# A change to a kernel

A Trainium2 kernel in raw Bass. Each change is traced through the code before it is run; then its result is given, and at the end why.

## The inputs

From the reference program:

~~~python
kernel_name = 'mk_adaln_d1_jaxref_r8_9651f8'
~~~

The reference program's inputs, by name, type and shape:

~~~text
L0_attn_x: float32 [16, 256, 128]
L0_attn_Wq: float32 [128, 128]
L0_attn_bq: float32 [128]
L0_attn_Wk: float32 [128, 128]
L0_attn_bk: float32 [128]
L0_attn_Wv: float32 [128, 128]
L0_attn_bv: float32 [128]
L0_attn_Wo: float32 [128, 128]
L0_attn_bo: float32 [128]
L0_attn_W1: float32 [128, 512]
L0_attn_b1: float32 [512]
L0_attn_W2: float32 [512, 128]
L0_attn_b2: float32 [128]
L0_attn_g1: float32 [128]
L0_attn_beta1: float32 [128]
L0_attn_g2: float32 [128]
L0_attn_beta2: float32 [128]
L0_ffn_W_r: float32 [128, 128]
L0_ffn_W_k: float32 [128, 128]
L0_ffn_W_v: float32 [128, 128]
L0_ffn_mu_r: float32 [128]
L0_ffn_mu_k: float32 [128]
L0_c: float32 [16, 128]
L0_wmod: float32 [128, 768]
~~~

## The kernel

This version passes the check below. Parts that the changes do not touch are left out, as marked.

~~~python
from contextlib import ExitStack
import numpy as np
import concourse.bass as bass
from concourse import mybir
F32 = mybir.dt.float32
BF16 = mybir.dt.bfloat16
ALU = mybir.AluOpType
ACT = mybir.ActivationFunctionType
S, L, D = 16, 256, 128
NC = L // 128
H, DH = 16, 8
# ... lines 12 to 20 stand in the diff
        def sb(name, shape, dt=F32):
            return ctx.enter_context(nc.sbuf_tensor(name, shape, dt))
        def sem(name):
            return ctx.enter_context(nc.semaphore(name))
        banks = [ctx.enter_context(nc.psum_tensor(f"bank{i}", [128, 512], F32)) for i in range(8)]
        kqvo = sb("kqvo", [128, 4, D])
        wk, wq, wv, wo = (kqvo[:, i, :] for i in range(4))
        w12 = sb("w12", [128, 2, FF * 128])
# ... lines 29 to 42 stand in the diff
        silu2 = sb("silu2", [128, S])
        siluT = sb("siluT", [128, S])
        modT = sb("modT", [128, KINDS, S])
        row_in = sb("row_in", [S, 3, D])
        gate_sign = sb("gate_sign", [S, 2, D])
        gate_pos = sb("gate_pos", [S, 2, D])
        gate_size = sb("gate_size", [S, 2, D])
# ... lines 50 to 60 stand in the diff
        n1 = [sb(f"n1_{p}", [128, NC, D]) for p in range(2)]
# ... lines 62 to 68 stand in the diff
        ksum = a_sb[:, D:D + 1]
        kv_raw = sb("kv_raw", [128, D])
        kvs = sb("kvs", [128, D + H])
        den = sb("den", [128, NC, H])
        rden = sb("rden", [128, NC, H])
        att = sb("att", [128, NC, D])
        attT = sb("attT", [128, L])
        ny = sb("ny", [128, NC, D])
        x1T = sb("x1T", [128, L])
        hid = sb("hid", [128, FF, L])
# ... lines 79 to 82 left out
        keepT = sb("keepT", [128, 2, L])
        mixT = sb("mixT", [128, 2, L])
        tanh_r = sb("tanh_r", [128, NC, D])
        relu_k = sb("relu_k", [128, L])
        ksqT = sb("ksqT", [128, L])
        wv_gate = sb("wv_gate", [128, D])
        prod = sb("prod", [128, NC, D])
        out_sb = sb("out_sb", [128, NC, D])
        NORMS = ("n1", "ny", "z", "n3")
        stats = {n: sb(f"stats_{n}", [128, NC, 6]) for n in NORMS}
        mv = {n: sb(f"mv_{n}", [128, NC, 2]) for n in NORMS}
# ... lines 94 to 100 stand in the diff
        gm_in = [sem(f"gm_in{p}") for p in range(2)]
# ... lines 102 to 108 stand in the diff
         kk_mm, kv_mm) = map(sem, ("hT_mm u_mm x1T_mm v_mm k_mm q_mm attT_mm w1a_mm w1b_mm h2T_mm y_mm aks_mm "
                                   "z_mm r_mm kk_mm kv_mm").split())
        (hT_ok, x1T_ok, expk_ok, expq_ok, attT_ok, hida_ok, hidb_ok, keep_ok, a_ok, tanh_ok, reluk_ok, ksq_ok) = map(
            sem, ("hT_ok x1T_ok expk_ok expq_ok attT_ok hida_ok hidb_ok keep_ok a_ok tanh_ok reluk_ok "
                 "ksq_ok").split())
        (n1_ok, ny_ok, n3_ok, k_ok, q_ok, wvm_ok, kvr_ok, den_ok, rden_ok, att_ok, z1_ok, x2_ok, mix_ok,
         prod_ok) = map(sem, ("n1_ok ny_ok n3_ok k_ok q_ok wvm_ok kvr_ok den_ok rden_ok att_ok z1_ok x2_ok mix_ok "
# ... lines 116 to 122 stand in the diff
        out_dram = out.rearrange("s (c p) d -> s p c d", p=128)
        def chunked(bank):
            return bank[:, 0:NC * D].rearrange("p (c d) -> p c d", c=NC)
        def steps(eng, step):
            for t in range(STEPS_DEEP + 1):
                step(0, t)
            with eng.Fori(STEPS_DEEP // 2, S // 2 - 1) as j:
                for off in (1, 2):
                    step(j, off)
            for t in range(S - 1, S + STEPS_DEEP):
                step(0, t)
        def live(j, off):
            return not isinstance(j, int) or 0 <= off < S
        def draining(j, off):
            return isinstance(j, int) and off >= S
        def hidden_bank(j, off):
            return banks[3] if draining(j, off) else banks[6]
        def need(eng, signal, count, most=S):
            if isinstance(count, int):
                count = min(count, most)
                if count <= 0:
                    return
            eng.wait_ge(signal, count)
        block = ctx.enter_context(nc.Block())
# ... lines 147 to 155 stand in the diff
            sp.dma_start(scratch["bv"], bv_rows[:, :]).then_inc(bv_stored, 16)
            sp.wait_ge(bv_stored, 16)
            def load_bv(j, off):
                if not live(j, off):
                    return
                s, p = 2 * j + off, off % 2
                need(sp, kvr_ok, s - 1)
                sp.dma_start(bv_row[p][:, :], scratch["bv"][bass.ds(s, 1), :].broadcast_to([128, D])).then_inc(bv_in[p], 16)
            def load_gm(j, off):
# ... lines 165 to 167 left out
                need(sp, wvg_ok, s - 1)
                sp.dma_start(gm_rows[p][:, :, :],
                             scratch["rows"][bass.ds(s, 1), :, :].broadcast_to([128, 3, D])).then_inc(gm_in[p], 16)
            def store(j, off):
# ... lines 172 to 174 left out
                need(sp, out_ok, s + 1)
                sp.dma_start(out_dram[bass.ds(s, 1), :, :, :].squeeze(0), out_sb[:, :, :]).then_inc(stored, 16)
            load_bv(0, 0)
            load_bv(0, 1)
            sp.wait_ge(gate_ok, 4)
            sp.dma_start(scratch["rows"], mod_rows[:, :, :]).then_inc(rows_stored, 16)
            sp.wait_ge(rows_stored, 16)
            def step(j, off):
                if not isinstance(j, int) or off > 0:
                    load_bv(j, off + 1)
                load_gm(j, off - 2)
                store(j, off - 4)
            steps(sp, step)
            sp.wait_ge(stored, 16 * S)
# ... lines 189 to 204 stand in the diff
            def step(j, off):
                t = 2 * j + off
                sa, sb_, sd, sc = t, t - 1, t - 2, t - 4
                if live(j, off):
# ... lines 209 to 219 stand in the diff
                    if isinstance(j, int) and sc == 0:
                        act.wait_ge(shift_cols, 2)
                    nc.scalar.activation(keepT[:, :, 0:1], modT[:, FIRST:FIRST + 2, bass.ds(sc, 1)], ACT.Copy)
                    for i in range(2):
                        last = nc.scalar.activation(keepT[:, i, 1:L], banks[2][:, 0:L - 1], ACT.Identity,
                                                    scale=mod_col(KEEP + i, sc), bias=mod_col(SB, sc))
                    last.then_inc(keep_ok, 1)
# ... lines 227 to 241 stand in the diff
                    nc.scalar.activation(attT[:, :], banks[0][:, 0:L], ACT.Copy).then_inc(attT_ok, 1)
                if live(j, off - 2):
# ... lines 244 to 250 stand in the diff
                    nc.scalar.activation(a_sb[:, :], banks[3][:, 0:D + 1], ACT.Copy).then_inc(a_ok, 1)
                if live(j, off - 4):
                    need(act, kk_mm, sc + 1)
                    nc.scalar.activation(relu_k[:, :], banks[2][:, 0:L], ACT.Relu).then_inc(reluk_ok, 1)
                    need(act, reluk_ok, sc + 1)
                    nc.scalar.activation(ksqT[:, :], relu_k[:, :], ACT.Square).then_inc(ksq_ok, 1)
                    need(act, prod_ok, sc)
                    need(act, r_mm, sc + 1)
                    nc.scalar.activation(tanh_r[:, :, :], chunked(banks[4]), ACT.Tanh, scale=0.5).then_inc(tanh_ok, 1)
            steps(act, step)
        @block.gpsimd
        def _(pool):
            nc.gpsimd.memset(ident[:, :], 0.0).then_inc(const_pool, 1)
            nc.gpsimd.memset(headmask[:, :, :], 1.0).then_inc(const_pool, 1)
            pool.wait_ge(const_pool, 2)
            nc.gpsimd.affine_select(out=ident[:, :], in_=ident[:, :], compare_op=ALU.not_equal, fill=1.0, base=0,
# ... lines 267 to 272 left out
            pool.dma_start(row_in[:, :, :], a["rows"].rearrange("(a k) d -> a k d", a=1).broadcast_to([S, 3, D])).then_inc(row_loaded, 16)
            pool.wait_ge(const_dve, 5)
            def norm_scale(name, count):
                need(pool, mv_ok[name], count)
                nc.gpsimd.tensor_tensor(vare[name][:, :], mv[name][:, :, 1], eps[:, :], ALU.add).then_inc(vare_ok[name], 1)
                need(pool, vare_ok[name], count)
                nc.gpsimd.tensor_tensor(rstd[name][:, :], vare[name][:, :], power[:, :], ALU.pow).then_inc(rstd_ok[name], 1)
            norm_scale("n1", 1)
            def step(j, off):
                t = 2 * j + off
                sa, sb_, sd, sp_, sc = t, t - 1, t - 2, t - 3, t - 4
                if live(j, off + 1):
                    norm_scale("n1", sa + 2)
                if live(j, off - 4):
                    need(pool, v_mm, sc)
                    if isinstance(j, int) and sc == 0:
# ... lines 289 to 294 stand in the diff
                    need(pool, a_ok, sa + 1)
                    nc.gpsimd.tensor_tensor(kvs[:, D:D + H], headmask[:, :, 0], ksum.broadcast_to([128, H]),
                                            ALU.mult).then_inc(s16_ok, 1)
                if live(j, off - 1):
                    norm_scale("ny", sb_ + 1)
                if live(j, off):
                    need(pool, kvr_ok, sa + 1)
                    nc.gpsimd.tensor_tensor(kvs[:, 0:D], kv_raw[:, :], headmask[:, :, :].rearrange("p h d -> p (h d)"),
                                            ALU.mult).then_inc(kv_ok, 1)
                if live(j, off - 2):
                    need(pool, x2_ok, sd)
                    need(pool, gm_in[off % 2], 16 * (j + (off - 2) // 2 + 1), 16 * S)
                    nc.gpsimd.tensor_tensor(xb[:, :, :], x_all[:, bass.ds(NC * sd, NC), :],
                                            gm_rows[off % 2][:, GB_ROW:GB_ROW + 1, :].broadcast_to([128, NC, D]),
                                            ALU.add).then_inc(xb_ok, 1)
                    norm_scale("z", sd + 1)
                if live(j, off - 4):
                    need(pool, stored, 16 * sc, 16 * S)
                    need(pool, prod_ok, sc + 1)
                    nc.gpsimd.tensor_tensor(out_sb[:, :, :], x2[off % 2][:, :, :], prod[:, :, :],
                                            ALU.add).then_inc(out_ok, 1)
            steps(pool, step)
        @block.vector
        def _(dve):
            nc.vector.memset(ones[:, :], 1.0).then_inc(const_dve, 1)
            nc.vector.memset(neg1[:, :], -1.0).then_inc(const_dve, 1)
            nc.vector.memset(ones3[:, :], 1.0).then_inc(const_dve, 1)
            nc.vector.memset(eps[:, :], EPS_LN).then_inc(const_dve, 1)
            nc.vector.memset(power[:, :], -0.5).then_inc(const_dve, 1)
            def norm_stats(name, source):
                for c in range(NC):
                    ins = nc.vector.bn_stats(stats[name][:, c, :], source(c))
# ... lines 327 to 332 left out
                    ins = nc.vector.bn_aggr(mv[name][:, c, :], stats[name][:, c, :])
                ins.then_inc(mv_ok[name], 1)
            def normalise(name, dest, source, count, signal):
                need(dve, rstd_ok[name], count)
                for c in range(NC):
                    last = nc.vector.tensor_scalar(dest[:, c, :], source(c), mv[name][:, c, 0:1], rstd[name][:, c:c + 1],
                                                   ALU.subtract, ALU.mult)
# ... lines 340 to 346 stand in the diff
                nc.vector.scalar_tensor_tensor(gate_size[:, :, :], raw, -1.0, gate_pos[:, :, :], ALU.mult,
                                               ALU.max).then_inc(gate_ok, 1)
                dve.wait_ge(gate_ok, 2)
                nc.vector.scalar_tensor_tensor(gates[:, :, :], gate_sign[:, :, :], -1.0, gate_size[:, :, :], ALU.add,
                                               ALU.mult).then_inc(gate_ok, 1)
                dve.wait_ge(gate_ok, 3)
                nc.vector.tensor_tensor(mod_rows[:, G_ROW, :], gates[:, 0, :], row_in[:, 0, :], ALU.mult)
                nc.vector.tensor_tensor(mod_rows[:, GB_ROW, :], gates[:, 0, :], row_in[:, 1, :], ALU.mult)
                nc.vector.tensor_scalar(mod_rows[:, GATE_ROW, :], gates[:, 1, :], 0.5, None, ALU.mult).then_inc(gate_ok, 1)
            def x_chunk(j, off):
                return lambda c: x_all[:, bass.ds(NC * (2 * j + off) + c, 1), :].squeeze(1)
            dve.wait_ge(x_in[0], 16)
            norm_stats("n1", x_chunk(0, 0))
            norm_mv("n1", 1)
            dve.wait_ge(tanh_c_ok, 1)
            nc.vector.scalar_tensor_tensor(silu2[:, :], tanh_c[:, :], 1.0, cols[:, 0:S], ALU.add, ALU.mult).then_inc(silu_ok, 1)
            dve.wait_ge(silu_ok, 1)
            nc.vector.tensor_scalar(siluT[:, :], silu2[:, :], 0.5, None, ALU.mult).then_inc(silu_ok, 1)
# ... lines 365 to 396 stand in the diff
                dve.wait_ge(shift_cols, 1)
                nc.vector.tensor_tensor(modT[:, KEEP:KEEP + 2, :], modT[:, CB:CB + 1, :].broadcast_to([128, 2, S]),
                                        modT[:, MOVE:MOVE + 2, :], ALU.subtract).then_inc(shift_cols, 1)
            def step_end(j, off):
                t = 2 * j + off
                sd, sc = t - 2, t - 4
                z = chunked(banks[6])
                if live(j, off - 2):
                    need(dve, z_mm, sd + 1)
                    norm_stats("z", lambda c: z[:, c, :])
                if live(j, off - 4):
                    need(dve, tanh_ok, sc + 1)
                    need(dve, v_mm, sc + 1)
                    nc.vector.scalar_tensor_tensor(prod[:, :, :], tanh_r[:, :, :], 1.0, chunked(banks[5]), ALU.add,
                                                   ALU.mult).then_inc(prod_ok, 1)
                if live(j, off - 2):
                    norm_mv("z", sd + 1)
            def step(j, off):
                t = 2 * j + off
                sa, sb_, sd, sp_, sc = t, t - 1, t - 2, t - 3, t - 4
                u = banks[1][:, 0:NC * (D + H)].rearrange("p (c e) -> p c e", c=NC)
                y = chunked(banks[1])
                z = chunked(banks[6])
                x2_p = x2[(off - 3) % 2]
# ... lines 421 to 428 stand in the diff
                        last = nc.vector.scalar_tensor_tensor(mixT[:, i, :], banks[2][:, 0:L], modT[:, MOVE + i, bass.ds(sc, 1)],
                                                              keepT[:, i, :], ALU.mult, ALU.add)
                    last.then_inc(mix_ok, 1)
                def next_n1():
                    need(dve, aks_mm, sa)
                    normalise("n1", n1[(off + 1) % 2], x_chunk(j, off + 1), sa + 2, n1_ok)
                if live(j, off + 1):
                    if isinstance(j, int) and t in (0, 3):
                        dve.wait_ge(x_in[1 if t == 0 else 2], 16)
                    norm_stats("n1", x_chunk(j, off + 1))
                    need(dve, stats_ok["n1"], sa + 2)
                if live(j, off - 1):
                    need(dve, u_mm, sb_ + 1)
                    nc.vector.tensor_scalar(den[:, :, :], u[:, :, D:D + H], EPS_ATTN, None, ALU.add).then_inc(den_ok, 1)
                if live(j, off + 1):
                    norm_mv("n1")
                if live(j, off - 1):
                    need(dve, den_ok, sb_ + 1)
# ... lines 447 to 449 left out
                if live(j, off - 3):
                    need(dve, rstd_ok["z"], sp_ + 1)
                    for c in range(NC):
                        last = nc.vector.scalar_tensor_tensor(z1[:, c, :], z[:, c, :], mv["z"][:, c, 0:1],
                                                              gm_rows[(off - 3) % 2][:, G_ROW, :], ALU.subtract, ALU.mult)
                    last.then_inc(z1_ok, 1)
                if live(j, off - 1):
                    need(dve, rden_ok, sb_ + 1)
                    for c in range(NC):
                        last = nc.vector.tensor_tensor(att[:, c, :].rearrange("p (h d) -> p h d", h=H),
                                                       u[:, c, 0:D].rearrange("p (h d) -> p h d", h=H),
                                                       rden[:, c, :].unsqueeze(2).broadcast_to([128, H, DH]), ALU.mult)
                    last.then_inc(att_ok, 1)
                if live(j, off):
                    need(dve, expk_ok, sa + 1)
                    nc.vector.scalar_tensor_tensor(k_sb[:, :, :], exp_k[:, :, :], 1.0, chunked(banks[4]), ALU.min,
                                                   ALU.max).then_inc(k_ok, 1)
                if live(j, off - 3):
                    need(dve, xb_ok, sp_ + 1)
                    need(dve, out_ok, sp_ - 1)
                    need(dve, z1_ok, sp_ + 1)
                    for c in range(NC):
                        last = nc.vector.scalar_tensor_tensor(x2_p[:, c, :], z1[:, c, :], rstd["z"][:, c:c + 1],
                                                              xb[:, c, :], ALU.mult, ALU.add)
# ... lines 474 to 480 left out
                if isinstance(j, int) and t < 3:
# ... lines 482 to 484 left out
                if live(j, off - 1):
                    need(dve, y_mm, sb_ + 1)
                    norm_stats("ny", lambda c: y[:, c, :])
                if live(j, off) and not (isinstance(j, int) and t < 3):
                    q_elu()
                if live(j, off - 1):
                    norm_mv("ny", sb_ + 1)
                if live(j, off - 3):
                    need(dve, h2T_mm, sp_)
                    normalise("n3", n3, lambda c: x2_p[:, c, :], sp_ + 1, n3_ok)
                if live(j, off):
                    need(dve, a_ok, sa + 1)
                    need(dve, bv_in[off % 2], 16 * (j + off // 2 + 1), 16 * S)
                    need(dve, kv_mm, sa + 1)
                    nc.vector.scalar_tensor_tensor(kv_raw[:, :], bv_row[off % 2][:, :], ksum, banks[3][:, 0:D],
                                                   ALU.mult, ALU.add).then_inc(kvr_ok, 1)
# ... lines 501 to 507 stand in the diff
        @block.tensor
# ... lines 509 to 525 stand in the diff
                nc.tensor.matmul(banks[3][0:S, 0:D], modT[:, SA, :], wv, start=True, stop=True).then_inc(bv_mm, 1)
            def transpose_in(bank, tile, signal):
# ... lines 528 to 539 stand in the diff
                        last = nc.tensor.matmul(banks[6][:, c * D:(c + 1) * D], hid[:, f, c * 128:(c + 1) * 128], w2[:, f, :],
                                                start=False, stop=(f == FF - 1 and c == NC - 1))
                return last
            def mix_products(j, off):
                sc = 2 * j + off - 4
                if live(j, off - 4):
                    if isinstance(j, int) and sc == 0:
                        pe.wait_ge(mix_loaded, 16)
                    need(pe, mix_ok, sc + 1)
                    nc.tensor.matmul(banks[2][:, 0:L], wkT, mixT[:, 1, :], start=True, stop=True).then_inc(kk_mm, 1)
                    need(pe, k_ok, sc + 5)
                    for c in range(NC):
                        last = nc.tensor.matmul(banks[4][:, c * D:(c + 1) * D], mixT[:, 0, c * 128:(c + 1) * 128], wrT,
                                                start=True, stop=True)
                    last.then_inc(r_mm, 1)
            def step(j, off):
                t = 2 * j + off
                sa, sb_, sd, sc = t, t - 1, t - 2, t - 4
                if live(j, off):
                    need(pe, n1_ok, sa + 1)
                    need(pe, attT_ok, sa - 1)
# ... lines 561 to 567 stand in the diff
                    need(pe, hida_ok, sd)
                    transpose_in(banks[7], ny, x1T_mm)
                if live(j, off - 4):
                    need(pe, n3_ok, sc + 1)
                    need(pe, reluk_ok, sc)
                    transpose_in(banks[2], n3, h2T_mm)
                if live(j, off - 1):
                    need(pe, s16_ok, sb_ + 1)
                    need(pe, kv_ok, sb_ + 1)
                    need(pe, q_ok, sb_ + 1)
                    need(pe, ny_ok, sb_)
                    for c in range(NC):
                        last = nc.tensor.matmul(banks[1][:, c * (D + H):(c + 1) * (D + H)], qT[:, c * 128:(c + 1) * 128],
                                                kvs[:, :], start=True, stop=True)
                    last.then_inc(u_mm, 1)
                if live(j, off):
# ... lines 584 to 606 stand in the diff
                    else:
                        need(pe, z1_ok, sd)
                    for f in range(2):
                        last = nc.tensor.matmul(hidden_bank(j, off)[:, f * L:(f + 1) * L], w1[:, (2 + f) * 128:(3 + f) * 128],
                                                x1T[:, :], start=True, stop=True)
                    last.then_inc(w1b_mm, 1)
                if draining(j, off):
                    mix_products(j, off)
                if live(j, off - 1):
                    need(pe, att_ok, sb_ + 1)
                    need(pe, hT_ok, sb_ + 2)
                    transpose_in(banks[0], att, attT_mm)
                if live(j, off):
                    need(pe, k_ok, sa + 1)
                    need(pe, kvr_ok, sa)
# ... lines 622 to 648 stand in the diff
                    need(pe, a_ok, sa + 1)
                    need(pe, wvm_ok, sa + 1)
                    nc.tensor.matmul(banks[3][:, 0:D], a_sb[:, 0:D], wv_mod[:, :], start=True, stop=True).then_inc(kv_mm, 1)
                if live(j, off - 2):
                    feed_forward_out(0, 2)
                if live(j, off - 4):
                    need(pe, ksq_ok, sc + 1)
                    need(pe, wvg_ok, sc + 1)
                    need(pe, q_ok, sc + 5)
# ... lines 658 to 661 left out
                if live(j, off - 2):
                    feed_forward_out(2, FF).then_inc(z_mm, 1)
            steps(pe, step)
def kernel(**inputs):
    import concourse.bacc as bacc
    from concourse.bass_utils import run_bass_kernel_spmd
    nc = bacc.Bacc("TRN2", target_bir_lowering=False, num_devices=1)
    attn = {n: inputs[f"L0_attn_{n}"] for n in ("x", "Wq", "bq", "Wk", "bk", "Wv", "bv", "Wo", "bo", "W1", "b1", "W2", "b2",
                                               "g1", "beta1", "g2", "beta2")}
    ffn = {n: inputs[f"L0_ffn_{n}"] for n in ("W_r", "W_k", "W_v", "mu_r", "mu_k")}
    laid_out = {
# ... lines 673 to 684 stand in the diff
    for name, arr in laid_out.items():
        arr = np.ascontiguousarray(arr)
        arrays[f"in_{name}"] = arr
        aps[name] = nc.dram_tensor(f"in_{name}", arr.shape, mybir.dt.from_np(arr.dtype), kind="ExternalInput").ap()
    out = nc.dram_tensor("out", (S, L, D), F32, kind="ExternalOutput").ap()
    scratch = {"bv": nc.dram_tensor("bv_rows_dram", (S, D), F32, kind="Internal").ap(),
               "rows": nc.dram_tensor("mod_rows_dram", (S, 3, D), F32, kind="Internal").ap()}
# ... lines 692 to 694 left out
~~~

## The check

Each version is built for the chip and then run in the instruction-level simulator with its race detector on. The run must end, and the outputs must be finite and agree with the reference within bounds. A version can fail by a data race, a semaphore race, a deadlock, NaN or inf, wrong values, a read of memory that it has not written, or a refusal by the build. The simulator fills memory that was never written with NaN and refuses most reads of bytes that still belong to an earlier tile. The race detector takes semaphore waits and drains, with what follows from them, as order. Queue order serves between TensorE's matmuls and transposes, except in the row-tile case below; on another engine it does not order a compute instruction's write after an earlier compute instruction's read, whatever the distance. It also counts as data races, when nothing orders them, two engines on one PSUM bank and 32-partition quadrant, reads included; two matmuls from different row tiles of one tiling mode into one bank and quadrant; and two Pool instructions in which different Q7 cores both read or both write the same 16 partitions, the cores being counted from each operand's start partition. A wait on an engine's compute instruction covers its earlier compute instructions. Most reads of SBUF or PSUM bytes last written under another tensor's name are refused, padding included.

## Change 1, to the kernel above

~~~diff
--- before.py
+++ after.py
@@ -12,9 +12,10 @@
 FF = 4
 EPS_ATTN = 1e-6
 EPS_LN = 1e-5
-WARM = 7
+WARM = 6
 STEPS_DEEP = 4
-CA, CB, SA, SB, MOVE, KEEP, FIRST, KINDS = 0, 1, 2, 3, 4, 6, 8, 10
+G1, BETA1, MU, B1, BQ, B2, BO, COLS = (S + i for i in (0, 1, 2, 4, 8, 9, 10, 13))
+CA, CB, SA, SB, MOVE, KEEP, FIRST, SABO, KINDS = 0, 1, 2, 3, 4, 6, 8, 10, 11
 G_ROW, GB_ROW, GATE_ROW = range(3)
 def build(nc, a, out, scratch):
     with ExitStack() as ctx:
@@ -29,14 +30,17 @@
         w1, w2 = w12[:, 0, :], w12[:, 1, :].rearrange("p (f d) -> p f d", f=FF)
         mix_w = sb("mix_w", [128, 3, D])
         wrT, wkT, wvT = (mix_w[:, i, :] for i in range(3))
-        cols = sb("cols", [128, S + 8])
+        cols = sb("cols", [128, COLS])
         wmod = sb("wmod", [128, 6 * D])
         ident = sb("ident", [128, 128])
         ones = sb("ones", [128, 1])
         headmask = sb("headmask", [128, H, DH])
         power = sb("power", [128, NC])
         eps = sb("eps", [128, NC])
-        ones3 = sb("ones3", [3, L], BF16)
+        ones3 = sb("ones3", [3, 128], BF16)
+        bq_col = sb("bq_col", [128, 1])
+        b1_cols = sb("b1_cols", [128, FF])
+        beta1_b2 = sb("beta1_b2", [128, 1])
         neg1 = sb("neg1", [128, 1])
         table_load = sb("table_load", [128, 1])
         tanh_c = sb("tanh_c", [128, S])
@@ -50,11 +54,12 @@
         gates = sb("gates", [S, 2, D])
         mod_rows = sb("mod_rows", [S, 3, D])
         bv_rows = sb("bv_rows", [S, D])
-        bias3 = sb("bias3", [3, 4, D])
+        bias3 = sb("bias3", [3, D])
+        bias_k = sb("bias_k", [3, D])
         part_mask = sb("part_mask", [3, 2])
-        high = [sb(f"high{i}", [3, 4, D], BF16) for i in range(2)]
-        rest = sb("rest", [3, 4, D])
-        bias_parts = sb("bias_parts", [3, 4, D], BF16)
+        high = [sb(f"high{i}", [3, D], BF16) for i in range(2)]
+        rest = sb("rest", [3, D])
+        bias_parts = sb("bias_parts", [3, D], BF16)
         x_all = sb("x_all", [128, S * NC, D])
         bv_row = [sb(f"bv_row{p}", [128, D]) for p in range(2)]
         gm_rows = [sb(f"gm_rows{p}", [128, 3, D]) for p in range(2)]
@@ -62,7 +67,9 @@
         hT = [sb(f"hT{p}", [128, L]) for p in range(2)]
         exp_k = sb("exp_k", [128, NC, D])
         k_sb = sb("k_sb", [128, NC, D])
+        k_pair = sb("k_pair", [128, D])
         exp_q = sb("exp_q", [128, L])
+        relu_q = sb("relu_q", [128, L])
         qT = sb("qT", [128, L])
         a_sb = sb("a_sb", [128, D + 1])
         wv_mod = sb("wv_mod", [128, D])
@@ -94,7 +101,8 @@
         vare = {n: sb(f"vare_{n}", [128, NC]) for n in NORMS}
         rstd = {n: sb(f"rstd_{n}", [128, NC]) for n in NORMS}
         x_in = [sem(f"x_in{i}") for i in range(3)]
-        cols_loaded, wmod_loaded, kq_loaded = map(sem, ("cols_loaded", "wmod_loaded", "kq_loaded"))
+        cols_loaded, kq_loaded = sem("cols_loaded"), sem("kq_loaded")
+        wmod_loaded = [sem(f"wmod_loaded{i}") for i in range(2)]
         wvo_loaded, w12_loaded, mix_loaded = map(sem, ("wvo_loaded", "w12_loaded", "mix_loaded"))
         row_loaded, bias_loaded, bv_stored, rows_stored = map(sem, ("row_loaded", "bias_loaded", "bv_stored", "rows_stored"))
         bv_in = [sem(f"bv_in{p}") for p in range(2)]
@@ -102,7 +110,8 @@
         stored = sem("stored")
         const_pool, const_dve = sem("const_pool"), sem("const_dve")
         tanh_c_ok, silu_ok = sem("tanh_c_ok"), sem("silu_ok")
-        cols_mm, gates_mm, bv_mm = sem("cols_mm"), sem("gates_mm"), sem("bv_mm")
+        cols_mm, gates_mm, bv_mm, bias_mm, b1_mm = map(sem, ("cols_mm", "gates_mm", "bv_mm", "bias_mm", "b1_mm"))
+        bq_ok, b1_ok = sem("bq_ok"), sem("b1_ok")
         parts, cols_ok, bv_ok = sem("parts"), sem("cols_ok"), sem("bv_ok")
         gate_ok, shift_cols = sem("gate_ok"), sem("shift_cols")
         (hT_mm, u_mm, x1T_mm, v_mm, k_mm, q_mm, attT_mm, w1a_mm, w1b_mm, h2T_mm, y_mm, aks_mm, z_mm, r_mm,
@@ -116,7 +125,7 @@
                               "prod_ok").split())
         stats_ok = {n: sem(f"stats_ok_{n}") for n in NORMS}
         mv_ok = {n: sem(f"mv_ok_{n}") for n in NORMS}
-        s16_ok, kv_ok, xb_ok, wvg_ok, out_ok = map(sem, "s16_ok kv_ok xb_ok wvg_ok out_ok".split())
+        s16_ok, kv_ok, xb_ok, wvg_ok, out_ok, pair_ok = map(sem, "s16_ok kv_ok xb_ok wvg_ok out_ok pair_ok".split())
         vare_ok = {n: sem(f"vare_ok_{n}") for n in NORMS}
         rstd_ok = {n: sem(f"rstd_ok_{n}") for n in NORMS}
         x_dram = a["x"].rearrange("s (c p) d -> p (s c) d", p=128)
@@ -147,9 +156,11 @@
         @block.sync
         def _(sp):
             sp.dma_start(x_all[:, 0:NC, :], x_dram[:, 0:NC, :]).then_inc(x_in[0], 16)
+            sp.dma_start(wmod[:, 0:2 * D], a["wmod"][:, 0:2 * D]).then_inc(wmod_loaded[0], 16)
             sp.dma_start(kqvo[:, 0:2, :], a["kqvo"][:, 0:2, :]).then_inc(kq_loaded, 16)
             sp.dma_start(kqvo[:, 2:4, :], a["kqvo"][:, 2:4, :]).then_inc(wvo_loaded, 16)
             sp.dma_start(x_all[:, NC:4 * NC, :], x_dram[:, NC:4 * NC, :]).then_inc(x_in[1], 16)
+            sp.dma_start(wmod[:, 2 * D:], a["wmod"][:, 2 * D:]).then_inc(wmod_loaded[1], 16)
             sp.dma_start(w12[:, :, :], a["w12"]).then_inc(w12_loaded, 16)
             sp.dma_start(x_all[:, 4 * NC:, :], x_dram[:, 4 * NC:, :]).then_inc(x_in[2], 16)
             sp.wait_ge(bv_ok, 1)
@@ -189,16 +200,12 @@
         @block.scalar
         def _(act):
             act.dma_start(cols[:, :], a["cols"]).then_inc(cols_loaded, 16)
-            act.dma_start(wmod[:, :], a["wmod"]).then_inc(wmod_loaded, 16)
-            act.dma_start(bias3[:, :, :], a["bias"].rearrange("(a k) d -> a k d", a=1).broadcast_to([3, 4, D])).then_inc(bias_loaded, 16)
             act.wait_ge(const_dve, 2)
             nc.scalar.activation(table_load[:, :], neg1[:, :], ACT.Tanh)
+            act.dma_start(bias3[:, :], a["bk"].rearrange("(a d) -> a d", a=1).broadcast_to([3, D])).then_inc(bias_loaded, 16)
             act.wait_ge(cols_loaded, 16)
             nc.scalar.activation(tanh_c[:, :], cols[:, 0:S], ACT.Tanh, scale=0.5).then_inc(tanh_c_ok, 1)
             act.dma_start(mix_w[:, :, :], a["mix_w"]).then_inc(mix_loaded, 16)
-            def col(i):
-                return cols[:, S + i:S + i + 1]
-            g1_col, beta1_col = col(0), col(1)
             act.wait_ge(cols_ok, 1)
             def mod_col(kind, s):
                 return modT[:, kind, bass.ds(s, 1)]
@@ -209,11 +216,11 @@
                     need(act, y_mm, sa - 1)
                     need(act, hT_mm, sa + 1)
                     nc.scalar.activation(hT[off % 2][:, :], banks[0][:, 0:L], ACT.Identity, scale=mod_col(CA, sa),
-                                         bias=mod_col(SA, sa)).then_inc(hT_ok, 1)
+                                         bias=mod_col(SABO, sa)).then_inc(hT_ok, 1)
                 if live(j, off - 2):
                     need(act, x1T_mm, sd + 1)
-                    nc.scalar.activation(x1T[:, :], banks[7][:, 0:L], ACT.Identity, scale=g1_col,
-                                         bias=beta1_col).then_inc(x1T_ok, 1)
+                    nc.scalar.activation(x1T[:, :], banks[7][:, 0:L], ACT.Identity, scale=cols[:, G1:G1 + 1],
+                                         bias=beta1_b2[:, :]).then_inc(x1T_ok, 1)
                 if live(j, off - 4):
                     need(act, mix_ok, sc)
                     need(act, h2T_mm, sc + 1)
@@ -227,15 +234,21 @@
                 if live(j, off):
                     need(act, k_mm, sa + 1)
                     nc.scalar.activation(exp_k[:, :, :], chunked(banks[4]), ACT.Exp, bias=neg1[:, :]).then_inc(expk_ok, 1)
+                    if isinstance(j, int) and t == 0:
+                        act.wait_ge(bq_ok, 1)
+                    need(act, q_ok, sa)
                     need(act, q_mm, sa + 1)
-                    nc.scalar.activation(exp_q[:, :], banks[5][:, 0:L], ACT.Exp, bias=neg1[:, :]).then_inc(expq_ok, 1)
+                    nc.scalar.activation(exp_q[:, :], banks[5][:, 0:L], ACT.Exp, bias=bq_col[:, :])
+                    nc.scalar.activation(relu_q[:, :], banks[5][:, 0:L], ACT.Relu, bias=bq_col[:, :]).then_inc(expq_ok, 1)
                     act.wait_ge(wvo_loaded, 16)
                     need(act, kv_mm, sa)
                     nc.scalar.activation(wv_mod[:, :], wv, ACT.Copy, scale=mod_col(CA, sa)).then_inc(wvm_ok, 1)
                 if live(j, off - 2):
+                    if isinstance(j, int) and sd == 0:
+                        act.wait_ge(b1_ok, 1)
                     need(act, w1a_mm, sd + 1)
                     for f in range(2):
-                        last = nc.scalar.activation(hid[:, f, :], banks[7][:, f * L:(f + 1) * L], ACT.Relu, bias=col(4 + f))
+                        last = nc.scalar.activation(hid[:, f, :], banks[7][:, f * L:(f + 1) * L], ACT.Relu, bias=b1_cols[:, f:f + 1])
                     last.then_inc(hida_ok, 1)
                 if live(j, off - 1):
                     need(act, attT_mm, sb_ + 1)
@@ -244,7 +257,7 @@
                     need(act, w1b_mm, sd + 1)
                     for f in range(2, FF):
                         last = nc.scalar.activation(hid[:, f, :], hidden_bank(j, off)[:, (f - 2) * L:(f - 1) * L], ACT.Relu,
-                                                    bias=col(4 + f))
+                                                    bias=b1_cols[:, f:f + 1])
                     last.then_inc(hidb_ok, 1)
                 if live(j, off):
                     need(act, aks_mm, sa + 1)
@@ -289,6 +302,10 @@
                         pool.wait_ge(mix_loaded, 16)
                     nc.gpsimd.tensor_tensor(wv_gate[:, :], wvT, gm_rows[off % 2][:, GATE_ROW, :],
                                             ALU.mult).then_inc(wvg_ok, 1)
+                if live(j, off):
+                    need(pool, aks_mm, sa)
+                    need(pool, k_ok, sa + 1)
+                    nc.gpsimd.tensor_tensor(k_pair[:, :], k_sb[:, 0, :], k_sb[:, 1, :], ALU.add).then_inc(pair_ok, 1)
                 if live(j, off - 3):
                     norm_scale("n3", sp_ + 1)
                 if live(j, off):
@@ -340,7 +357,7 @@
                 last.then_inc(signal, 1)
             def gate_rows():
                 dve.wait_ge(gates_mm, 1)
-                raw = banks[2][0:S, 0:2 * D].rearrange("p (k d) -> p k d", k=2)
+                raw = banks[2][0:S, 2 * S:2 * S + 2 * D].rearrange("p (k d) -> p k d", k=2)
                 nc.vector.tensor_scalar(gate_sign[:, :, :], raw, 0.0, 2.0, ALU.is_ge, ALU.mult)
                 nc.vector.tensor_scalar(gate_pos[:, :, :], raw, 0.25, None, ALU.max).then_inc(gate_ok, 1)
                 dve.wait_ge(gate_ok, 1)
@@ -365,32 +382,36 @@
             dve.wait_ge(const_pool, 3)
             nc.vector.tensor_scalar(part_mask[:, 0:1], ident[0:3, 0:1], 1.0, None, ALU.subtract)
             nc.vector.tensor_scalar(part_mask[:, 1:2], ident[0:3, 2:3], -1.0, None, ALU.mult).then_inc(parts, 1)
+            nc.vector.tensor_tensor(beta1_b2[:, :], cols[:, BETA1:BETA1 + 1], cols[:, B2:B2 + 1], ALU.add)
+            dve.wait_ge(cols_mm, 1)
+            nc.vector.tensor_scalar(modT[:, CA, :], banks[1][:, 0:S], 1.0, None, ALU.add)
+            nc.vector.tensor_scalar(modT[:, SABO, :], banks[1][:, S:2 * S], cols[:, BO:BO + 1], None, ALU.add)
+            nc.vector.tensor_copy(modT[:, SA, :], banks[1][:, S:2 * S]).then_inc(cols_ok, 1)
+            normalise("n1", n1[0], x_chunk(0, 0), 1, n1_ok)
+            dve.wait_ge(bias_mm, 1)
+            nc.vector.tensor_tensor(bq_col[:, :], cols[:, BQ:BQ + 1], banks[6][:, 0:1], ALU.subtract).then_inc(bq_ok, 1)
             dve.wait_ge(bias_loaded, 16)
-            nc.vector.tensor_scalar(bias3[:, 0:2, :], bias3[:, 0:2, :], 1.0, None, ALU.add).then_inc(parts, 1)
-            def split_rows(first, last, done):
-                rows = slice(first, last)
-                source = bias3
-                for i in range(2):
-                    dve.wait_ge(parts, done + 2 * i)
-                    nc.vector.tensor_copy(high[i][:, rows, :], source[:, rows, :]).then_inc(parts, 1)
-                    dve.wait_ge(parts, done + 2 * i + 1)
-                    dest = bias_parts if i else rest
-                    nc.vector.scalar_tensor_tensor(dest[:, rows, :], high[i][:, rows, :], part_mask[:, i:i + 1],
-                                                   source[:, rows, :], ALU.mult, ALU.add).then_inc(parts, 1)
-                    source = rest
-            split_rows(0, 2, 2)
-            normalise("n1", n1[0], x_chunk(0, 0), 1, n1_ok)
-            dve.wait_ge(cols_mm, 1)
-            raw_cols = banks[1][:, 0:4 * S].rearrange("p (k s) -> p k s", k=4)
-            nc.vector.tensor_scalar(modT[:, CA:CB + 1, :], raw_cols[:, CA:CB + 1, :], 1.0, None, ALU.add)
-            nc.vector.tensor_copy(modT[:, SA:SB + 1, :], raw_cols[:, SA:SB + 1, :]).then_inc(cols_ok, 1)
+            nc.vector.scalar_tensor_tensor(bias_k[:, :], bias3[:, :], 1.0, banks[6][0:3, D:2 * D], ALU.add,
+                                           ALU.subtract).then_inc(parts, 1)
+            source = bias_k
+            for i in range(2):
+                dve.wait_ge(parts, 2 + 2 * i)
+                nc.vector.tensor_copy(high[i][:, :], source[:, :]).then_inc(parts, 1)
+                dve.wait_ge(parts, 3 + 2 * i)
+                dest = bias_parts if i else rest
+                nc.vector.scalar_tensor_tensor(dest[:, :], high[i][:, :], part_mask[:, i:i + 1], source[:, :], ALU.mult,
+                                               ALU.add).then_inc(parts, 1)
+                source = rest
             dve.wait_ge(row_loaded, 16)
-            gate_rows()
             dve.wait_ge(bv_mm, 1)
             nc.vector.tensor_tensor(bv_rows[:, :], banks[3][0:S, 0:D], row_in[:, 2, :], ALU.add).then_inc(bv_ok, 1)
             def shift_columns():
+                dve.wait_ge(cols_mm, 2)
+                nc.vector.tensor_scalar(modT[:, CB, :], banks[2][:, 0:S], 1.0, None, ALU.add)
+                nc.vector.tensor_copy(modT[:, SB, :], banks[2][:, S:2 * S]).then_inc(cols_ok, 1)
+                dve.wait_ge(cols_ok, 2)
                 for i in range(2):
-                    mu = cols[:, S + 2 + i:S + 3 + i]
+                    mu = cols[:, MU + i:MU + i + 1]
                     nc.vector.tensor_scalar(modT[:, FIRST + i, :], modT[:, SB, :], mu, None, ALU.mult)
                     last = nc.vector.tensor_scalar(modT[:, MOVE + i, :], modT[:, CB, :], mu, None, ALU.mult)
                 last.then_inc(shift_cols, 1)
@@ -421,8 +442,8 @@
                 step_end(j, off - 1)
                 def q_elu():
                     need(dve, expq_ok, sa + 1)
-                    nc.vector.scalar_tensor_tensor(qT[:, :], exp_q[:, :], 1.0, banks[5][:, 0:L], ALU.min,
-                                                   ALU.max).then_inc(q_ok, 1)
+                    nc.vector.scalar_tensor_tensor(qT[:, :], exp_q[:, :], 1.0, relu_q[:, :], ALU.min,
+                                                   ALU.add).then_inc(q_ok, 1)
                 def mix():
                     need(dve, keep_ok, sc + 1)
                     for i in range(2):
@@ -501,7 +522,10 @@
                 if live(j, off - 1):
                     normalise("ny", ny, lambda c: y[:, c, :], sb_ + 1, ny_ok)
                 if isinstance(j, int) and t == 0:
-                    split_rows(2, 4, 6)
+                    gate_rows()
+                if isinstance(j, int) and t == 1:
+                    dve.wait_ge(b1_mm, 1)
+                    nc.vector.tensor_tensor(b1_cols[:, :], cols[:, B1:B1 + FF], banks[6][:, 0:FF], ALU.subtract).then_inc(b1_ok, 1)
                     shift_columns()
             steps(dve, step)
             step_end(0, S + STEPS_DEEP - 1)
@@ -509,17 +533,31 @@
         def _(pe):
             pe.wait_ge(const_pool, 3)
             for _ in range(WARM):
-                nc.tensor.matmul(banks[6][:, 0:128], ident[:, :], ident[:, :], start=True, stop=True)
+                nc.tensor.matmul(banks[7][:, 0:128], ident[:, :], ident[:, :], start=True, stop=True)
+            def modulation_columns(bank, chunks):
+                for i, chunk in enumerate(chunks):
+                    last = nc.tensor.matmul(bank[:, i * S:(i + 1) * S], wmod[:, chunk * D:(chunk + 1) * D], siluT[:, :],
+                                            start=True, stop=True)
+                last.then_inc(cols_mm, 1)
             pe.wait_ge(silu_ok, 2)
-            pe.wait_ge(wmod_loaded, 16)
-            for i, chunk in enumerate((1, 4, 0, 3)):
-                last = nc.tensor.matmul(banks[1][:, i * S:(i + 1) * S], wmod[:, chunk * D:(chunk + 1) * D], siluT[:, :],
-                                        start=True, stop=True)
-            last.then_inc(cols_mm, 1)
-            for i, chunk in enumerate((2, 5)):
-                last = nc.tensor.matmul(banks[2][0:S, i * D:(i + 1) * D], siluT[:, :], wmod[:, chunk * D:(chunk + 1) * D],
-                                        start=True, stop=True)
-            last.then_inc(gates_mm, 1)
+            pe.wait_ge(wmod_loaded[0], 16)
+            modulation_columns(banks[1], (1, 0))
+            pe.wait_ge(kq_loaded, 16)
+            nc.tensor.matmul(banks[6][:, 0:1], wq, cols[:, BO:BO + 1], start=True, stop=True)
+            nc.tensor.matmul(banks[6][0:3, D:2 * D], cols[:, BO:BO + 3], wk, start=True, stop=True).then_inc(bias_mm, 1)
+            def second_modulation():
+                pe.wait_ge(wmod_loaded[1], 16)
+                modulation_columns(banks[2], (4, 3))
+                for i, chunk in enumerate((2, 5)):
+                    last = nc.tensor.matmul(banks[2][0:S, 2 * S + i * D:2 * S + (i + 1) * D], siluT[:, :],
+                                            wmod[:, chunk * D:(chunk + 1) * D], start=True, stop=True)
+                last.then_inc(gates_mm, 1)
+            def hidden_bias():
+                pe.wait_ge(w12_loaded, 16)
+                for f in range(FF):
+                    last = nc.tensor.matmul(banks[6][:, f:f + 1], w1[:, f * 128:(f + 1) * 128], cols[:, B2:B2 + 1],
+                                            start=True, stop=True)
+                last.then_inc(b1_mm, 1)
             def bv_product():
                 pe.wait_ge(cols_ok, 1)
                 pe.wait_ge(wvo_loaded, 16)
@@ -528,12 +566,9 @@
                 for c in range(NC):
                     last = nc.tensor.transpose(bank[:, c * 128:(c + 1) * 128], tile[:, c, :], ident[:, :])
                 last.then_inc(signal, 1)
-            def bias_into(bank, i):
-                nc.tensor.matmul(chunked(bank), ones3[:, 0:128], bias_parts[:, i:i + 1, :].broadcast_to([3, NC, D]),
-                                 start=True, stop=False)
             def residual_into(bank, tileT, c):
                 return nc.tensor.matmul(bank[:, c * D:(c + 1) * D], tileT[:, c * 128:(c + 1) * 128], ident[:, :],
-                                        start=False, stop=False, is_transpose=True)
+                                        start=(c == 0), stop=False, is_transpose=True)
             def feed_forward_out(f0, f1):
                 for f in range(f0, f1):
                     for c in range(NC):
@@ -561,7 +596,6 @@
                     transpose_in(banks[0], n1[off % 2], hT_mm)
                     if isinstance(j, int) and t == 0:
                         bv_product()
-                        pe.wait_ge(kq_loaded, 16)
                         pe.wait_ge(parts, 6)
                 if live(j, off - 2):
                     need(pe, ny_ok, sd + 1)
@@ -584,23 +618,23 @@
                     need(pe, hT_ok, sa + 1)
                     need(pe, k_ok, sa)
                     need(pe, tanh_ok, sa - 4)
-                    bias_into(banks[4], 0)
+                    nc.tensor.matmul(chunked(banks[4]), ones3[:, :], bias_parts[:, :].unsqueeze(1).broadcast_to([3, NC, D]),
+                                     start=True, stop=False)
                     for c in range(NC):
                         last = nc.tensor.matmul(banks[4][:, c * D:(c + 1) * D], hT[off % 2][:, c * 128:(c + 1) * 128],
                                                 wk, start=False, stop=(c == NC - 1))
                     last.then_inc(k_mm, 1)
                     need(pe, q_ok, sa)
                     need(pe, prod_ok, sa - 4)
-                    nc.tensor.matmul(banks[5][:, 0:L], bias_parts[:, 1, :], ones3[:, :], start=True, stop=False)
-                    nc.tensor.matmul(banks[5][:, 0:L], wq, hT[off % 2][:, :], start=False, stop=True).then_inc(q_mm, 1)
-                if live(j, off - 2):
-                    if isinstance(j, int) and sd == 0:
-                        pe.wait_ge(w12_loaded, 16)
+                    nc.tensor.matmul(banks[5][:, 0:L], wq, hT[off % 2][:, :], start=True, stop=True).then_inc(q_mm, 1)
+                if live(j, off - 2):
                     need(pe, x1T_ok, sd + 1)
                     for f in range(2):
                         last = nc.tensor.matmul(banks[7][:, f * L:(f + 1) * L], w1[:, f * 128:(f + 1) * 128], x1T[:, :],
                                                 start=True, stop=True)
                     last.then_inc(w1a_mm, 1)
+                    if isinstance(j, int) and sd == 0:
+                        pe.wait_ge(b1_ok, 1)
                     if draining(j, off):
                         need(pe, kvr_ok, S)
                         need(pe, hidb_ok, sd)
@@ -622,27 +656,26 @@
                     for c in range(NC):
                         nc.tensor.matmul(banks[3][:, 0:D], n1[off % 2][:, c, :], k_sb[:, c, :], start=(c == 0),
                                          stop=(c == NC - 1))
-                    for c in range(NC):
-                        last = nc.tensor.matmul(banks[3][:, D:D + 1], k_sb[:, c, :], ones[:, :], start=(c == 0),
-                                                stop=(c == NC - 1))
-                    last.then_inc(aks_mm, 1)
-                if live(j, off - 1):
-                    if isinstance(j, int) and sb_ == 0:
-                        pe.wait_ge(parts, 10)
+                if live(j, off - 1):
                     need(pe, attT_ok, sb_ + 1)
-                    bias_into(banks[1], 2)
                     for c in range(NC):
                         residual_into(banks[1], hT[(off - 1) % 2], c)
                         last = nc.tensor.matmul(banks[1][:, c * D:(c + 1) * D], attT[:, c * 128:(c + 1) * 128], wo,
                                                 start=False, stop=(c == NC - 1))
                     last.then_inc(y_mm, 1)
+                if live(j, off):
+                    need(pe, pair_ok, sa + 1)
+                    nc.tensor.matmul(banks[3][:, D:D + 1], k_pair[:, :], ones[:, :], start=True, stop=True).then_inc(aks_mm, 1)
+                if isinstance(j, int) and t == 0:
+                    second_modulation()
+                if isinstance(j, int) and t == 1:
+                    hidden_bias()
                 if not draining(j, off):
                     mix_products(j, off)
                 if live(j, off - 2):
                     need(pe, hidb_ok, sd + 1)
                     if draining(j, off):
                         need(pe, z1_ok, sd)
-                    bias_into(banks[6], 3)
                     for c in range(NC):
                         residual_into(banks[6], x1T, c)
                 if live(j, off):
@@ -673,12 +706,13 @@
         "x": attn["x"],
         "wmod": inputs["L0_wmod"],
         "cols": np.concatenate([np.asarray(inputs["L0_c"]).T]
-                               + [np.reshape(v, (-1, 128)).T for v in (attn["g1"], attn["beta1"], ffn["mu_r"],
-                                                                      ffn["mu_k"], attn["b1"])], axis=1),
+                               + [np.reshape(v, (-1, 128)).T for v in (
+                                   attn["g1"], attn["beta1"], ffn["mu_r"], ffn["mu_k"], attn["b1"], attn["bq"],
+                                   attn["b2"], attn["bo"], attn["bo"], attn["bo"])], axis=1),
         "kqvo": np.stack([attn[n] for n in ("Wk", "Wq", "Wv", "Wo")], axis=1),
         "w12": np.stack([attn["W1"], np.reshape(attn["W2"], (FF, 128, D)).transpose(1, 0, 2).reshape(128, FF * D)], axis=1),
         "mix_w": np.stack([np.asarray(ffn[n]).T for n in ("W_r", "W_k", "W_v")], axis=1),
-        "bias": np.stack([attn[n] for n in ("bk", "bq", "bo", "b2")]),
+        "bk": attn["bk"],
         "rows": np.stack([attn[n] for n in ("g2", "beta2", "bv")]),
     }
     arrays, aps = {}, {}
~~~

### Trace

1. Hunks in the diff's order.
- Constants: `WARM` 7 to 6, column indices `G1 … COLS`, `SABO = 10`, `KINDS = 11`.
- Tiles: `cols` grows to S+13 columns; `ones3` narrows; `bq_col`, `b1_cols`, `beta1_b2`, `bias_k`, `k_pair`, `relu_q` are new; the bias tiles lose a dimension.
- Semaphores: `wmod_loaded` becomes a pair; `bias_mm`, `b1_mm`, `bq_ok`, `b1_ok`, `pair_ok` are new.
- SP and ACT queues: wmod loads in two halves on SP; ACT loads only `bk`.
- ACT: hT bias is `SABO`, x1T bias is `beta1_b2`, q gets Exp and Relu with `bq_col`, hid uses `b1_cols`.
- Pool: `k_pair` sum.
- DVE: start-up reordered, `gate_rows` moves to t=0, `b1_cols` and `shift_columns` to t=1, new q formula.
- PE: warm-up on bank 7, split modulation, bias products in bank 6, start flag on the residual transpose, ksum by `k_pair`.
- Host: `cols` has 13 extra columns, `bk` replaces `bias`.

2. Column layout. S=16 gives G1=16, BETA1=17, MU=18, B1=20, BQ=24, B2=25, BO=26, COLS=29. The host list is g1, beta1, mu_r, mu_k, b1 (4), bq, b2, bo three times: 13 columns in that order. `modulation_columns(banks[1], (1, 0))` puts chunk 1 (CA) at 0:S and chunk 0 (SA) at S:2S; the old order (1,4,0,3) for CA,CB,SA,SB agrees. `(4, 3)` gives CB, SB. The first DMA, 0:2D, holds chunks 0 and 1; the second holds 2 to 5. Indices close.

3. Algebra of the folded biases. hT now holds h + bo. K: the bank gets (h+bo)@wk plus bk + 1 − bo@wk, because `bias_k` is `bias3 + 1 - banks[6][0:3, D:2*D]` and that product has lhsT `cols[:, BO:BO + 3]`, three rows of bo@wk. That leaves k+1, and Exp with −1 stays right. Q: `bq_col` = bq − wq.T bo, so Exp gives exp(q), Relu gives relu(q), and `min(exp,1) + relu` is elu+1. The residual in y is h+bo, as wanted. x1T holds x1+b2; `b1_cols` = b1 − w1.T b2 removes it from the hidden input and keeps it in the residual. The V path uses n1, CA and the unaltered `modT[:, SA, :]`, so bo does not leak there.

4. Bias splitting counts. The mask pair makes `parts` 1, `bias_k` 2, then waits 2, 3, 4, 5 give 3, 4, 5, 6. PE waits `parts, 6`. The last writer is `bias_parts`, so PE reads finished bytes. Partition masks (0,−1,−1) and (0,0,−1) give high, middle and low parts as needed.

5. Does the residual accumulate properly without the bias matmul first? Bank 1: the c=0 transpose has `start=True`, which clears the bank's bits and overwrites 0:128; the attT product adds. The c=1 transpose has start=False on clear bits, so it overwrites 128:256 and sets them; the next product adds. The Trainium skill says of PSUM that a matmul without first_mm overwrites where the bit is clear, and that an fp32 transpose sets its bits. Bank 6 gets both transposes first and then `feed_forward_out` with start=False. Old u data in columns 0:272 is not added.

6. Bank 6 at start-up. PE writes column 0, then D:2D on three partitions; the second start clears bits, not data. DVE reads both after `bias_mm`. The next PE write is `hidden_bias` at t=1, after `pe.wait_ge(parts, 6)`, which follows both reads. DVE then reads 0:FF after `b1_mm`. The next writer is w1b at t=2, behind `pe.wait_ge(b1_ok, 1)`. Warm-up in bank 7 shares its engine with the first transposes there.

7. Bank 2. At t=0 PE writes 0:32 on 128 partitions and 32:288 on 16. `cols_mm` reaches 2 before the gate matmuls finish; could DVE read 0:32 meanwhile? `shift_columns` runs at t=1, after `gate_rows` waited `gates_mm` at t=0, so all writes are done. PE next touches bank 2 at t=4 behind `n3_ok` 1, issued by DVE at t=3, after those reads. Bank 1 columns are read before `cols_ok` 1, which PE waits in `bv_product`, and u is written only at t=1.

8. Start-up sources. beta1_b2 reads `cols` on DVE after `tanh_c_ok`, which ACT issued after `cols_loaded`; PE reads cols after `silu_ok` 2, which carries the same order. `kq_loaded` now precedes the bias products. `beta1_b2` and `SABO` precede `cols_ok` 1, which ACT waits. `bq_ok` and `b1_ok` are waited by ACT at t=0 and t=2. `shift_cols` 2 is waited by ACT at t=4, and SB precedes it. In `shift_columns`, `dve.wait_ge(cols_ok, 2)` orders CB and SB before their reads on DVE.

9. k_pair. Pool waits `k_ok, sa + 1` before reading and `aks_mm, sa` before overwriting, so PE's earlier read is done. k_sb for t+1: DVE waits `expk_ok`, from ACT after `k_mm`, which PE issued after the `pair_ok` wait and the a products of t. Both of the earlier reads are ordered. At t=0 the zero count is skipped; at t=8 the counts are 8 and 9; at t=15, 15 and 16. Both Pool operands start at partition 0, and no PSUM is touched.

10. Deadlock through the new pair wait? At t Pool first needs n1 statistics (DVE early in t) and `v_mm, sc` (already issued at t−1). k_ok needs expk_ok, from k_mm, which PE issues before the pair wait. Before k_ok, DVE needs rden and, from Pool, the z scale, and the visible z one comes from Pool's step t−1. The rden lines are left out, but the visible Pool program has no rden work. PE's y work needs attT_ok, whose att precedes k_ok on DVE. ACT reaches attT after exp_q, wv_mod and hida, whose PE products are already issued. No cycle appears.

11. Other start-up waits. At t=0, PE runs `second_modulation` before kv_mm; it waits only for a DMA. DVE takes kv_mm, then `gate_rows`. SP loads both bv rows before `sp.wait_ge(gate_ok, 4)`, so kvr at t=0 has its row. At t=1, `hidden_bias` precedes kv_mm and needs w12, whose load does not depend on the steps. DVE then gives b1_ok, which PE and ACT wait at t=2. This closes.

12. q buffers. ACT waits `q_ok, sa` before rewriting exp_q and relu_q, so DVE's earlier reads are done; `expq_ok` on Relu covers Exp. V overwrites bank 5 behind `q_ok, sc + 5`, which follows ACT's reads. qT is rewritten after expq_ok, which follows q_mm and hence u of the same step. Bank 3's ksum start clears only bits of the finished a group, and ACT reads after `aks_mm`.

13. Operand rules: DVE adds at most one PSUM input per instruction, M=3 and N=1 matmuls stay within one bank, and 2S+2D = 288 columns fit 512. Space growth is small.

14. No fault is found. The riskiest new access is Pool's read of k_sb against DVE's next write, closed by `need(pe, pair_ok, sa + 1)` before the next k_mm. The restarted transpose accumulation is the second risk, closed by `start=(c == 0)`. The forecast is a pass.

Verdict before the run: it passes the check (chance of passing: 85 in 100).

### Result

The version passed the check.

## Why change 1 passed

A near version failed with a data race:

~~~text
PsumBankConflict: PSUM bank conflict (core 0): PE WRITE(bank6) and the earlier DVE READ(bank6) both use PSUM bank 6, partitions 0-31, and nothing orders them: the earlier instruction is DVE instruction #62 and engine PE is only synchronized with DVE instructions through #61.
Prior Instruction I-954 : DVE TensorTensor wait:S[b1_mm]>=1 out=[dt.float32@b1_cols_set:[[4, 128], [1, 4]]] in=[dt.float32@cols_set+20:[[29, 128], [1, 4]], dt.float32@bank6_set:[[512, 128], [1, 4]]] op=AluOpType.subtract  update:S[b1_ok]++1
[cut]
~~~

From that version to this one:

~~~diff
--- before.py
+++ after.py
@@ -634,4 +634,6 @@
                                                 start=True, stop=True)
                     last.then_inc(w1a_mm, 1)
+                    if isinstance(j, int) and sd == 0:
+                        pe.wait_ge(b1_ok, 1)
                     if draining(j, off):
                         need(pe, kvr_ok, S)
~~~

The place most easily broken is bank 6 at the end of start-up. At t=1 `hidden_bias` has PE write `banks[6][:, f:f + 1]`, and DVE reads `banks[6][:, 0:FF]` into `b1_cols`. At t=2 `hidden_bank` returns `banks[6]`, so PE's second pair of hidden products writes the same bank.

The version that passes puts `pe.wait_ge(b1_ok, 1)` between them, for sd=0. The other waits there do not serve: `need(pe, z1_ok, sd)` has count 0 and is skipped. `need(pe, ny_ok, sd + 1)` reaches only the ny normalisation, which DVE issues just before the `b1_cols` subtract. ACT's own `b1_ok` wait guards `hid`, and PE does not wait for that before this write.

The near version lacks exactly these two lines. Its message names the DVE subtract that updates `b1_ok` as instruction #62, with PE synchronized only through #61. The PE side is cut from the message; it is likely the first matmul of that t=2 pair.

The rule comes from the check and the message: two engines on one bank and quadrant need an order. The Trainium skill's PSUM page also says to guard PSUM by semaphore per bank and quadrant.

On a chip. No chip run of this version is shown, and a pass in the simulator leaves that open.

The trace in hindsight. The forecast was right. Step 6 decided it: it follows bank 6 from the `hidden_bias` write through DVE's read to the t=2 write, and names `pe.wait_ge(b1_ok, 1)`, the line whose absence failed the near version. Step 14 ranks `k_pair` as riskiest, but that access was closed in step 9.

Step 5 is false in one number: "Old u data in columns 0:272". The u products cover NC*(D+H) = 2*144 = 288 columns, so 0:288; the argument stands. Step 1 is loose on the loads: the two `wmod` DMAs carry 2*D and 4*D columns, not halves, and ACT still loads `cols` and `mix_w` besides `bk`; nothing later rests on it.

Step 10 leans in part on the left-out rden lines, and says so. The pass settles its deadlock doubt and step 3's bias algebra for this check.

To carry over. When start-up work borrows a PSUM bank that a steady loop later writes, check that some wait before the loop's first write covers the borrowing read: the reader's own signal serves, or that of a later compute instruction on its engine. A wait on that engine's preceding instruction does not cover the read.
